# A change to a kernel

A Trainium2 kernel in raw Bass. Each change is traced through the code before it is run; then its result is given, and at the end why.

## The inputs

The reference program's inputs, by name, type and shape:

~~~text
x: float32 [100000, 64]
src: int32 [50000]
dst: int32 [50000]
edge_attr_64: float32 [50000, 64]
L0_gnn_W1: float32 [64, 64]
L0_gnn_b1: float32 [64]
L0_gnn_W2: float32 [64, 64]
L0_gnn_b2: float32 [64]
L1_gnn_deg_hist: int32 [32]
L1_gnn_W_e: float32 [64, 64]
L1_gnn_b_e: float32 [64]
L1_gnn_W_pre: float32 [192, 64]
L1_gnn_b_pre: float32 [64]
L1_gnn_W_post: float32 [832, 64]
L1_gnn_b_post: float32 [64]
L1_gnn_W_lin: float32 [64, 64]
L1_gnn_b_lin: float32 [64]
~~~

## The kernel

This version passes the check below. Parts that the changes do not touch are left out, as marked.

~~~python
import concourse.bass as bass
from concourse import mybir
from contextlib import ExitStack
F32, F16, BF16 = mybir.dt.float32, mybir.dt.float16, mybir.dt.bfloat16
I32, U32 = mybir.dt.int32, mybir.dt.uint32
ALU = mybir.AluOpType
ACT = mybir.ActivationFunctionType
AX = mybir.AxisListType.X
N, E, D, P = 100000, 50000, 64, 128
TILES = 4
GROUP = TILES * P
GROUPS = -(-E // GROUP)
# ... lines 13 to 19 left out
EP = GROUPS * GROUP
TAIL = (E - (GROUPS - 1) * GROUP) // TILES
DTAIL = (N - (2 * GROUPS - 1) * GROUP) // TILES
DEFAULT = EP
FAR = 1 << 20
# ... lines 25 to 29 left out
EPS = 1e-5
SYNC_WEIGHTS = 14
BINS = 32
assert GROUPS % SLOTS == 2 and 0 < DTAIL <= P and (E - (GROUPS - 1) * GROUP) % TILES == 0
def need(eng, sem, value):
    if not isinstance(value, int) or value > 0:
# ... lines 36 to 43 left out
    def link(self, ins):
        ins.then_inc(self.sem, 1)
        self.k += 1
        self.eng.wait_ge(self.sem, self.base + self.k)
# ... lines 48 to 59 left out
def before(i, s, n=1):
    back = -((s - n) // SLOTS)
    if isinstance(i, int) and i < back:
        return None
    return (i - back if back else i), (s - n) % SLOTS
def following(i, s):
    if isinstance(i, int) and (i, s) == LAST:
# ... lines 67 to 71 left out
def late(i, s):
    return isinstance(i, int) and SLOTS * i + s >= GROUPS - SLOTS
def uses(s):
    return len(range(s, GROUPS, SLOTS))
def gnn(nc, x, src, dst, edge_attr, W1, b1, W2, b2, deg_hist, W_e, b_e, W_pre, b_pre,
        W_post, b_post, W_lin, b_lin, out):
    with ExitStack() as ctx:
        def sb(name, shape, dt=F32):
            return ctx.enter_context(nc.sbuf_tensor(name, shape, dt))
        def sem(name):
            return ctx.enter_context(nc.semaphore(name))
        def each_slot(name):
            return [sem(f"{name}_{s}") for s in range(SLOTS)]
        hop1 = nc.dram_tensor("hop1", (EP + 1, D), F32).ap()
        hop2 = nc.dram_tensor("hop2", (EP + 1, D), F32).ap()
        xboth_d = nc.dram_tensor("xboth_d", (GROUPS * P, 2 * TILES * D), F32).ap()
        slots_d = nc.dram_tensor("slots_d", (EP, 1), I32).ap()
        masks_d = nc.dram_tensor("masks_d", (1, 2 * EP), BF16).ap()
        sidx_d = nc.dram_tensor("sidx_d", (EP, 1), I32).ap()
        rec_d = nc.dram_tensor("rec_d", (EP, 5), I32).ap()
        low512_d = nc.dram_tensor("low512_d", (1, EP), F16).ap()
        frec_d = nc.dram_tensor("frec_d", (EP, 3), F32).ap()
# ... lines 94 to 100 stand in the diff
        part_i = sb("part_i", [R, GROUP], I32)
        rec_all = sb("rec_all", [R, GROUP, 5], I32)
        low512_all = sb("low512_all", [R, GROUP], F16)
        frec_all = sb("frec_all", [R, GROUP, 3])
        ends = sb("ends", [1, 2, P])
        first_idx = sb("first_idx", [P, 2, SLOTS, TILES], I32)
        carry = sb("carry", [1, R + 1])
        carry_col = sb("carry_col", [R, 1])
        upper = sb("upper", [P, P])
        iota_hi = sb("iota_hi", [P, COLS], F16)
        row_of = sb("row_of", [P, CHUNKS])
        hot_lo = [sb(f"hot_lo{k}", [P, P], F16) for k in range(TILES)]
        hot_hi = [sb(f"hot_hi{k}", [P, COLS], F16) for k in range(TILES)]
# ... lines 114 to 118 left out
        eps_col = sb("eps_col", [P, 1])
        one_col = sb("one_col", [P, 1])
        sign = sb("sign", [P, 1])
        w1 = sb("w1", [D + 1, D])
        w2 = sb("w2", [D + 1, D])
        b1row = sb("b1row", [1, D])
        b1relu = sb("b1relu", [1, D])
        b2all = sb("b2all", [P, D])
        we = sb("we", [D, D])
        wcat = sb("wcat", [P, 2, D])
        wpd = sb("wpd", [D, D])
        wpdT = sb("wpdT", [D, D])
        weT = sb("weT", [D, P])
        be_col = sb("be_col", [D, 1])
        wpe2 = sb("wpe2", [D, 2, D])
        bpre2 = sb("bpre2", [P, 1])
        bias2 = sb("bias2", [P, 1])
        sbias2 = sb("sbias2", [P, 1])
        wlin = sb("wlin", [D, D])
        wpx = sb("wpx", [D, D])
        wpxT = sb("wpxT", [D, D])
        wps = sb("wps", [P, 6, D])
        wpsT = sb("wpsT", [D, 6, P])
        wsh = sb("wsh", [D, 3, 3, D])
        wsum = sb("wsum", [D, 3, D])
        wshT = sb("wshT", [D, 3, D])
        wshTx = sb("wshTx", [D, D])
        bpost_col = sb("bpost_col", [D, 1])
        blin_row = sb("blin_row", [1, D])
        brow = sb("brow", [1, 3, D])
        crow = sb("crow", [1, D])
        bias_top = sb("bias_top", [P, 1])
        wext = sb("wext", [P, 2, D])
        browc = sb("browc", [1, 3 * D])
        f_ms = sb("f_ms", [P, 3 * D])
        f_xn = sb("f_xn", [P, 3 * D])
        f_h = sb("f_h", [D + 1, 3 * D])
        w_dense = sb("w_dense", [D + 1, D])
        hist_i = sb("hist_i", [P, BINS], I32)
        hist = sb("hist", [P, BINS])
        bins = sb("bins", [P, BINS])
        logb = sb("logb", [P, BINS])
        hl = sb("hl", [P, BINS])
        avg = sb("avg", [P, 8])
        coef = sb("coef", [P, 3])
        two_col = sb("two_col", [P, 2])
        ps = ctx.enter_context(nc.psum_tensor("ps", [P, 8, 512], F32))
        s_init = sem("constants_set")
# ... lines 167 to 169 left out
        s_ld = sem("edges_loaded")
        s_wld = sem("weights_loaded")
        s_iota = sem("positions_set")
        s_dv = sem("setup_vector")
        s_pe = sem("setup_products")
        s_ac = sem("setup_scalar")
# ... lines 176 to 178 left out
        s_def = sem("defaults_stored")
        s_wrow = sem("weight_rows_moved")
        s_wready = sem("weights_ready")
        s_recready = sem("records_ready")
        s_fready = sem("degree_records_ready")
        L = []
        for layer in (1, 2):
            n = lambda t: f"{t}{layer}"
            b = {}
            b["rec"] = [sb(n(f"rec{s}_"), [P, TILES, 5], I32) for s in range(SLOTS)]
            b["xd"] = [sb(n(f"xd{s}_"), [P, HALF, D]) for s in range(SLOTS)]
            if layer == 2:
                b["slots"] = [sb(n(f"slots{s}_"), [P, TILES], I32) for s in range(SLOTS)]
                b["low512"] = [sb(n(f"low512{s}_"), [P, GROUP], F16) for s in range(SLOTS)]
            b["keep"] = [sb(n(f"kp{s}_"), [D, GROUP], BF16) for s in range(SLOTS)]
# ... lines 194 to 200 left out
            b["S"] = [sb(n(f"S{s}_"), [D + 1, GROUP]) for s in range(2)]
# ... lines 202 to 208 left out
            for t in ("rows_read", "squared", "std_ready", "h_ready", "transposed",
                      "dT_ready", "scanned", "hop_product", "dense_product", "hop_ready", "dense_ready",
                      "hot_ready", "counted" if layer == 1 else "looked_up"):
# ... lines 212 to 218 left out
        c["slots"] = [sb(f"slots3{s}", [P, TILES], I32) for s in range(SLOTS)]
        c["sidx"] = [sb(f"sidx3{s}", [P, TILES], I32) for s in range(SLOTS)]
# ... lines 221 to 231 left out
        c["r2"], c["r1"] = big[0:4], big[4:6]
        c["catT"], c["msT"] = big[10:12]
# ... lines 234 to 240 left out
        slot_i, slot_hi, slot_lo = rank.bitcast(I32), filled.bitcast(I32), incl.bitcast(I32)
# ... lines 242 to 251 left out
        def grp(ap, i, s, rows=P):
            if isinstance(i, int):
                r0 = (SLOTS * i + s) * GROUP
                return ap[r0:r0 + rows * TILES].rearrange("(p k) f -> p (k f)", k=TILES)
            return ap[bass.ds(i * (SLOTS * GROUP) + s * GROUP, rows * TILES)].rearrange("(p k) f -> p (k f)", k=TILES)
        def last(i, s):
            return isinstance(i, int) and (i, s) == LAST
        def dense_rows(ap, layer, i, s):
            full = not (layer == 2 and last(i, s))
            rows = P if full else DTAIL
            off = (layer - 1) * GROUPS * GROUP
            if isinstance(i, int):
                r0 = off + (SLOTS * i + s) * GROUP
                v = ap[r0:r0 + rows * TILES]
            else:
                v = ap[bass.ds(i * (SLOTS * GROUP) + s * GROUP + off, rows * TILES)]
            return v.rearrange("(p k) f -> p (k f)", k=TILES), rows
        def spread_row(ap, i, s, parts, n=GROUP, step=GROUP):
            if isinstance(i, int):
                at = (SLOTS * i + s) * step
                v = ap[:, at:at + n]
            else:
                v = ap[:, bass.ds(i * (SLOTS * step) + s * step, n)]
            return v.to_broadcast([parts, n])
        def both(i, s, lo, hi):
            if isinstance(i, int):
                v = xboth_d[(SLOTS * i + s) * P:(SLOTS * i + s + 1) * P]
            else:
                v = xboth_d[bass.ds(i * (SLOTS * P) + s * P, P)]
            return v[:, lo * D:hi * D]
        col = lambda v: v.rearrange("(p o) -> p o", o=1)
        row = lambda v: v.rearrange("(o f) -> o f", o=1)
# ... lines 284 to 298 stand in the diff
                  (we[:, :], W_e), (be_col[:, :], col(b_e)),
                  (wcat[0:D, :, :], twice(W_pre[D:2 * D, :])), (wpd[:, :], W_pre[0:D, :]),
                  (wpe2[:, :, :], twice(W_pre[2 * D:3 * D, :])), (bpre2[0:D, :], col(b_pre)), (bpre2[D:P, :], col(b_pre)),
                  (wlin[:, :], W_lin), (wpx[:, :], W_post[0:D, :]), (bpost_col[:, :], col(b_post)),
                  (blin_row[:, :], row(b_lin)), (hist_i[:, :], row(deg_hist).to_broadcast([P, BINS]))]
        MEAN, MIN, MAX, STD = range(4)
        post = W_post[D:13 * D, :].rearrange("(j a f) c -> a f j c", j=3, a=4)
        for q, (a0, a1) in enumerate(((MEAN, STD), (MAX, MIN))):
            wloads += [(wps[0:D, 3 * q:3 * q + 3, :], post[a0]), (wps[D:P, 3 * q:3 * q + 3, :], post[a1])]
        for a in (MEAN, MIN, MAX):
            wloads.append((wsh[:, :, a, :], post[a]))
        @block.sync
        def _(sp):
            def hold(sem, value):
                need(sp, sem, value)
                settle(sp)
            with nc.allow_non_contiguous_dma(reason="four edges on each partition, columns of a bias"):
# ... lines 316 to 322 stand in the diff
                    sp.dma_start(d, v).then_inc(s_wld, 16)
            sp.wait_ge(s_recready, 1)
            flat2 = lambda v: v.rearrange("(r c) f -> r (c f)", c=GROUP)
            for d, v in ((masks_d.rearrange("o (r c) -> (o r) c", c=2 * GROUP),
                          masks_b[:, :, :].rearrange("r m c -> r (m c)")),
                         (flat2(sidx_d), sidx_all[:, :]),
                         (flat2(rec_d), rec_all[:, :, :].rearrange("r c f -> r (c f)")),
                         (low512_d.rearrange("o (r c) -> (o r) c", c=GROUP), low512_all[:, :])):
                sp.dma_start(d, v).then_inc(s_rec, 16)
            sp.wait_ge(s_rec, 64)
            b, q = L
            flat3 = lambda t: t.rearrange("p k f -> p (k f)")
            def record(b, i, s):
# ... lines 336 to 341 left out
                sp.dma_start(flat3(b["rec"][s][:, :, :]), grp(rec_d, i, s)).then_inc(b["idx_loaded"][s], 16)
            def inputs(b, i, s):
                layer = 1 if b is L[0] else 2
                hold(b["dense_ready"], (SLOTS * i + s) - SLOTS + 1)
                hold(b["scanned"], (SLOTS * i + s) - SLOTS + 1)
                v, r = dense_rows(x, layer, i, s)
                sp.dma_start(flat3(b["x8"][s][0:r, TILES:2 * TILES, :]), v).then_inc(b["inputs_loaded"][s], 16)
                sp.dma_start(b["keep"][s][:, :], spread_row(masks_d, i, s, D, GROUP, 2 * GROUP)).then_inc(
                    b["inputs_loaded"][s], 16)
            def save_rows(b, i, s):
                hold(b["rows_gathered"][s], TILES * 16 * (i + 1))
                hold(b["ends_gathered"][s], HALF * 16 * (i + 1))
                if b is L[0]:
                    sp.dma_start(both(i, s, 0, TILES), flat3(b["x8"][s][:, 0:TILES, :])).then_inc(
                        b["rows_saved"][s], 16)
                    sp.dma_start(both(i, s, TILES, TILES + HALF), flat3(b["xd"][s][:, :, :])).then_inc(
                        b["rows_saved"][s], 16)
                else:
                    sp.dma_start(grp(slots_d, i, s), b["slots"][s][:, :]).then_inc(b["rows_saved"][s], 16)
                    sp.dma_start(both(i, s, TILES + HALF, 2 * TILES), flat3(b["xd"][s][:, :, :])).then_inc(
                        b["rows_saved"][s], 16)
            def save_results(b, i, s):
# ... lines 364 to 367 left out
                sp.dma_start(v, flat3(b["o"][s][0:r, :, :])).then_inc(b["dense_stored"][s], 16)
                sp.dma_start(grp(hop1 if b is L[0] else hop2, i, s), flat3(b["z"][s][:, :, :])).then_inc(
# ... lines 370 to 378 left out
            def look(i, s):
                hold(q["hot_ready"], (SLOTS * i + s) - SLOTS + 1)
                sp.dma_start(q["low512"][s][:, :], spread_row(low512_d, i, s, P)).then_inc(q["idx_loaded"][s], 16)
                record(q, i, s)
            turns(sp, step1, 9, SAVE)
# ... lines 384 to 394 left out
            def step2(i, s):
                if not (isinstance(i, int) and i == 0):
# ... lines 397 to 399 left out
            turns(sp, step2, 9)
            after_last(lambda i, s: inputs(q, i, s), GATHER)
            sp.wait_ge(s_fready, 6)
            sp.dma_start(frec_d.rearrange("(r c) f -> r (c f)", c=GROUP),
                         frec_all[:, :, :].rearrange("r c f -> r (c f)")).then_inc(s_rec, 16)
            def slots3(i, s):
                hold(c["hop2_gathered"][s], 64 * i)
                sp.dma_start(c["slots"][s][:, :], grp(slots_d, i, s)).then_inc(c["idx_loaded"][s], 16)
            def early3(i, s):
                hold(c["summed"], (SLOTS * i + s) - SLOTS + 1)
                sp.dma_start(flat3(c["x8"][s][:, :, :]), both(i, s, 0, 2 * TILES)).then_inc(c["inputs_loaded"][s], 16)
                hold(c["scanned"], 2 * (SLOTS * i + s - SLOTS + 1))
                sp.dma_start(c["masks"][s][:, :, :].rearrange("p m c -> p (m c)"),
                             spread_row(masks_d, i, s, P, 2 * GROUP, 2 * GROUP)).then_inc(c["inputs_loaded"][s], 16)
            for s in range(SLOTS):
                sp.wait_ge(q["rows_saved"][s], 32)
# ... lines 416 to 420 left out
            for s in range(SLOTS):
                sp.wait_ge(b["rows_saved"][s], 32 * uses(s))
                sp.wait_ge(q["rows_saved"][s], 32 * uses(s))
            for s in range(SLOTS):
                early3(0, s)
            for s in range(SLOTS):
                sp.wait_ge(q["hop_stored"][s], 16 * uses(s))
            sp.wait_ge(s_rec, 80)
            def degrees(i, s):
                hold(c["out_ready"], (SLOTS * i + s) - SLOTS + 1)
                sp.dma_start(c["frec"][s][:, :, :].rearrange("p k f -> p (k f)"),
                             grp(frec_d, i, s)).then_inc(c["degrees_loaded"][s], 16)
            def targets(i, s):
                hold(c["out_stored"][s], 64 * i)
                sp.dma_start(c["sidx"][s][:, :], grp(sidx_d, i, s)).then_inc(c["target_loaded"][s], 16)
            def step3(i, s):
                if not (isinstance(i, int) and i == 0):
# ... lines 438 to 440 left out
                sp.dma_start(flat3(c["y8"][s][:, TILES:2 * TILES, :]), grp(hop2, i, s)).then_inc(c["inputs_loaded"][s], 16)
                hold(c["catT_done"], (SLOTS * i + s) - 1)
                rows = TAIL if last(i, s) else P
                sp.dma_start(c["cat"][s % 2][0:rows, :, D:2 * D],
                             grp(edge_attr, i, s, rows).rearrange("p (k f) -> p k f", f=D)).then_inc(
                                 c["inputs_loaded"][s], 16)
                if before(i, s, SCAN):
                    degrees(*before(i, s, SCAN))
                if before(i, s, FINISH):
                    targets(*before(i, s, FINISH))
            turns(sp, step3, 9)
            after_last(degrees, SCAN)
            after_last(targets, FINISH)
            for s in range(SLOTS):
                sp.wait_ge(c["out_stored"][s], 64 * uses(s))
        @block.gpsimd
# ... lines 457 to 463 stand in the diff
                               pattern=[[1, P]], channel_multiplier=-1).then_inc(s_ident, 1)
            pool.iota(iota_hi[:, :], pattern=[[1, COLS]], base=0, channel_multiplier=0,
                      allow_small_or_imprecise_dtypes=True).then_inc(s_iota, 1)
            pool.iota(row_of[:, :], pattern=[[P, CHUNKS]], base=0, channel_multiplier=1,
                      allow_small_or_imprecise_dtypes=True).then_inc(s_iota, 1)
            pool.iota(bins[:, :], pattern=[[1, BINS]], base=1, channel_multiplier=0,
                      allow_small_or_imprecise_dtypes=True).then_inc(s_iota, 1)
            def gather(dest, table, index, done):
                pool.indirect_dma_start(dest, None, table, bass.IndirectOffsetOnAxis(ap=index.bitcast(U32), axis=0)
                                        ).then_inc(done, 16)
            def scatter(table, index, source, done):
                pool.indirect_dma_start(table, bass.IndirectOffsetOnAxis(ap=index.bitcast(U32), axis=0), source,
                                        None, bounds_check=N - 1, oob_is_err=False).then_inc(done, 16)
            b, q = L
            def ends(b, i, s, at):
                for k in range(HALF):
                    index = first_idx[:, 1, s, at + k:at + k + 1] if isinstance(i, int) and i == 0 else (
                        b["rec"][s][:, at + k, 1:2])
                    gather(b["xd"][s][:, k, :], x, index, b["ends_gathered"][s])
            def step1(i, s):
                if isinstance(i, int) and i == 0:
# ... lines 485 to 490 left out
                for k in range(TILES):
                    index = first_idx[:, 0, s, k:k + 1] if isinstance(i, int) and i == 0 else b["rec"][s][:, k, 0:1]
                    gather(b["x8"][s][:, k, :], x, index, b["rows_gathered"][s])
                if not late(i, s):
                    ends(b, i, s, 0)
            turns(pool, step1, last=SLOTS)
            after_last(lambda i, s: ends(b, i, s, 0), SLOTS)
            for s in range(SLOTS):
                ends(q, 0, s, HALF)
            for s in range(SLOTS):
                pool.wait_ge(b["hop_stored"][s], 16 * uses(s))
            pool.wait_ge(s_def, 32)
            def rows2(i, s):
# ... lines 504 to 507 left out
                if not late(i, s) and not (isinstance(i, int) and i == 0):
                    ends(q, i, s, HALF)
                pool.wait_ge(q["slots_found"], SLOTS * i + s + 1)
                settle(pool)
                for k in range(TILES):
                    gather(q["x8"][s][:, k, :], hop1, q["slots"][s][:, k:k + 1], q["rows_gathered"][s])
            turns(pool, rows2, last=SLOTS)
            after_last(lambda i, s: ends(q, i, s, HALF), SLOTS)
# ... lines 516 to 527 left out
            def step3(i, s):
# ... lines 529 to 531 left out
                for k in range(TILES):
                    gather(c["y8"][s][:, k, :], hop2, c["slots"][s][:, k:k + 1], c["hop2_gathered"][s])
# ... lines 534 to 538 left out
        def _(pe):
            pe.wait_ge(s_ident, 2)
            pe.wait_ge(s_iota, 1)
# ... lines 542 to 551 left out
            ins.then_inc(s_pe, 1)
            pe.wait_ge(s_dv, 1)
            for j in range(3):
                mm(ps[0:D, 3, j * D:(j + 1) * D], wsum[:, j, :], wpdT[:, :])
            mm(ps[:, 4, 0:1], wpe2[:, :, :].rearrange("p a f -> p (a f)"), be_col[:, :])
            mm(ps[:, 4, 64:128], weT[:, :], wpe2[:, 0, :])
            for j in range(3):
                mm(ps[:, 5, j * D:(j + 1) * D], wpsT[:, j, :], wlin[:, :])
            for j in range(3):
                mm(ps[:, 6, j * D:(j + 1) * D], wpsT[:, 3 + j, :], wlin[:, :])
            mm(ps[0:1, 7, 0:D], bpost_col[:, :], wlin[:, :]).then_inc(s_pe, 1)
            pe.wait_ge(s_dv, 2)
            mm(ps[0:D, 0, 0:D], wshTx[:, :], wlin[:, :])
            for j in range(1, 3):
                mm(ps[0:D, 0, j * D:(j + 1) * D], wshT[:, j, :], wlin[:, :])
            mm(ps[0:D, 1, 0:D], wpxT[:, :], wlin[:, :])
            for j in range(3):
                mm(ps[0:1, 2, 0:D], coef[:, j:j + 1], f_ms[:, j * D:(j + 1) * D], start=j == 0, stop=j == 2)
            mm(ps[0:1, 6, 0:3 * D], bias_top[:, :], f_ms[:, :], stop=False)
            mm(ps[0:1, 6, 0:3 * D], sbias2[:, :], f_xn[:, :], start=False).then_inc(s_pe, 1)
            pe.wait_ge(s_dv, 3)
            T(ps[0:1, 3, 0:R], cnt[:, GROUP - 1:GROUP], ident[0:R, 0:R])
# ... lines 574 to 580 stand in the diff
                pe.wait_ge(b["dT_ready"], g + 1)
                need(pe, b["dense_ready"], g)
                for k in range(TILES):
                    ins = mm(b["pO"][:, k * D:(k + 1) * D], b["dT"][s % 2][:, k * P:(k + 1) * P], w_dense[:, :])
                ins.then_inc(b["dense_product"], 1)
            def transposes(b, i, s):
                g = SLOTS * i + s
                pe.wait_ge(b["h_ready"], g + 1)
                if b is L[1]:
                    pe.wait_ge(b["rows_gathered"][s], TILES * 16 * (i + 1))
                need(pe, b["dT_ready"], g)
                need(pe, b["scanned"], g - 1)
                settle(pe)
# ... lines 594 to 607 left out
            def count(i, s, tiles):
                g = SLOTS * i + s
                for k in tiles:
                    pe.wait_ge(L[0]["hot_ready"], TILES * g + k + 1)
                    for h in range(2):
                        ins = mm(pCount[:, h, :], hot_lo[k][:, :], hot_hi[k][:, h * BANK:(h + 1) * BANK],
                                 start=isinstance(i, int) and g + k == 0, stop=last(i, s) and k == TILES - 1)
# ... lines 615 to 639 left out
            for h in range(2):
                mm(ps[:, 6 + h, 0:BANK], upper[:, :], counts[:, h * BANK:(h + 1) * BANK])
                ins = mm(ps[:, 4 + h, 0:BANK], ones[:, 0:P], counts[:, h * BANK:(h + 1) * BANK])
# ... lines 643 to 670 left out
            def finals(i, s):
# ... lines 672 to 675 left out
                for k in range(TILES):
                    mm(pF[:, k, 0:3 * D], c["r2"][s][:, k:GROUP:TILES], f_xn[:, :], stop=False)
                    mm(pF[:, k, 0:D], ident[:, :], c["x2"][s][:, TILES + k, :], start=False, stop=False)
                    mm(pF[:, k, 0:3 * D], c["hdT"][s][:, k * P:(k + 1) * P], f_h[:, :], start=False, stop=False)
                    ins = mm(pF[:, k, 0:3 * D], c["msT"][:, k * P:(k + 1) * P], f_ms[:, :], start=False)
# ... lines 681 to 688 left out
            def step3(i, s):
# ... lines 690 to 707 left out
                pe.wait_ge(c["catT_ready"], g + 1)
                need(pe, c["scanned"], 2 * g)
                mm(pC[:, :], wcat[:, :, :].rearrange("p a f -> p (a f)"), c["catT"][:, :]).then_inc(c["msg_done"], 1)
                mm(pX[:, :], wext[:, :, :].rearrange("p a f -> p (a f)"), c["catT"][:, :]).then_inc(c["ext_done"], 1)
            turns(pe, step3, 9)
            finals(*divmod(GROUPS - 3, SLOTS))
            spread_transposes(*divmod(GROUPS - 2, SLOTS))
            back(*LAST)
            finals(*divmod(GROUPS - 2, SLOTS))
            spread_transposes(*LAST)
            finals(*LAST)
        @block.scalar
# ... lines 720 to 739 stand in the diff
                for k in range(lo, 2 * TILES):
                    ins = A(b["sq"][:, k, :], b["xc"][:, k, :], ACT.Square, accum_out=b["st"][:, 1, k:k + 1])
                ins.then_inc(b["squared"], 1)
                act.wait_ge(b["squared"], g + 1)
                A(b["st"][:, 2, lo:], b["st"][:, 1, lo:], ACT.Sqrt, bias=eps_col[:, :],
                  scale=1.0 / D).then_inc(b["std_ready"], 1)
                between()
            def roots(b, lo, g, between=None):
                act.wait_ge(b["rows_read"], g + 1)
                A(b["sq"][:, lo:, :], b["xc"][:, lo:, :], ACT.Square).then_inc(b["squared"], 1)
                if between:
                    between()
                act.wait_ge(b["sumsq_ready"], g + 1)
                A(b["st"][:, 2, lo:], b["st"][:, 1, lo:], ACT.Sqrt, bias=eps_col[:, :],
                  scale=1.0 / D).then_inc(b["std_ready"], 1)
            for layer in (1, 2):
                b = L[layer - 1]
                def stores(i, s):
                    g = SLOTS * i + s
                    act.wait_ge(b["hop_product"], g + 1)
                    need(act, b["hop_stored"][s], 16 * i)
                    A(flat3(b["z"][s][:, :, :]), b["pZ"][:, 0:TILES * D],
                      ACT.Relu if layer == 1 else ACT.Copy).then_inc(b["hop_ready"], 1)
# ... lines 763 to 768 stand in the diff
                    if layer == 2 and isinstance(i, int) and SLOTS * i + s == 2:
                        act.wait_ge(s_fready, 1)
                        A(logd[:, :], deg[:, :], ACT.Ln, bias=one_col[0:R, :]).then_inc(s_ac, 1)
                def evacuate(i, s):
                    g = SLOTS * i + s
                    act.wait_ge(b["transposed"], g + 1)
                    need(act, b["dense_product"], g - 1)
                    A(b["dT"][s % 2][0:D, :], b["pD"][0:D, :], ACT.Copy).then_inc(b["dT_ready"], 1)
                turns(act, step, 9)
                evacuate(*LAST)
                after_last(stores, RESULT + 1)
            def scaled(i, s):
# ... lines 781 to 816 left out
                    scaled(*before(i, s, SCAN))
                act.wait_ge(c["hdT_done"], g + 1)
                need(act, c["final_done"], g - SLOTS + 1)
                A(c["hdT"][s][0:D, :], pH[0:D, :], ACT.Copy).then_inc(c["hdT_ready"], 1)
            def rest(i, s):
                spread_root(i, s)
                spread_out(i, s)
            turns(act, step3, 9)
            sums_in(*LAST)
            rest(*divmod(GROUPS - 2, SLOTS))
            scaled(*LAST)
            rest(*LAST)
# ... lines 829 to 841 stand in the diff
            V.memset(coef[:, :], 0.0)
            V.memset(brow[:, :, :], 0.0)
            V.memset(bias_top[:, :], 0.0)
            for b in L:
                for s in range(2):
                    V.memset(b["dT"][s % 2][D:D + 1, :], 1.0)
                    V.memset(b["S"][s % 2][D:D + 1, :], 1.0)
            chain = Order(dve, s_wready, 0)
# ... lines 850 to 856 stand in the diff
            V.tensor_scalar(masks_b[:, 1, :], keep[:, :], -1.0, -LOW, ALU.add, ALU.mult)
            V.tensor_copy(rec_all[:, :, 0], srci[:, :])
            V.tensor_scalar(rec_all[:, :, 1], dsti[:, :], float(N - 1), None, ALU.min)
            V.scalar_tensor_tensor(sidx_all[:, :], same_next[:, :], float(FAR), dsti[:, :], ALU.mult, ALU.add)
            rec_f = rec_all[:, :, :].bitcast(F32)
            link(V.tensor_scalar(part_i[:, :], dsti[:, :], P - 1, None, ALU.bitwise_and))
            link(V.tensor_copy(rec_f[:, :, 2], part_i[:, :]))
            link(V.tensor_scalar(part_i[:, :], dsti[:, :], P.bit_length() - 1, None, ALU.logical_shift_right))
            link(V.tensor_copy(rec_f[:, :, 3], part_i[:, :]))
            link(V.tensor_scalar(part_i[:, :], srci[:, :], P * CHUNKS - 1, None, ALU.bitwise_and))
            link(V.tensor_copy(low512_all[:, :], part_i[:, :]))
            link(V.tensor_scalar(part_i[:, :], srci[:, :], (P * CHUNKS).bit_length() - 1, None,
# ... lines 869 to 923 stand in the diff
                    V.scalar_tensor_tensor(deg[:, :], whole[:, :], carry_col[:, :], cnt[:, :], ALU.mult,
                                           ALU.add).then_inc(s_fready, 1)
                elif n <= 4:
                    dve.wait_ge(s_fready, 1)
                    V.reciprocal(frec_all[:, part, 0], deg[:, part])
                elif n <= 8:
                    dve.wait_ge(s_ac, 4)
                    V.reciprocal(rlogd[:, part], logd[:, part]).then_inc(s_fready, 1)
                elif n == 9:
                    dve.wait_ge(s_fready, 5)
                    V.tensor_scalar(frec_all[:, :, 1], logd[:, :], avg[0:R, 4:5], None, ALU.mult)
                    V.tensor_scalar(frec_all[:, :, 2], rlogd[:, :], avg[0:R, 3:4], None, ALU.mult).then_inc(s_fready, 1)
            def wide(t, n):
                return t.rearrange("p (k o) -> p k o", o=1).to_broadcast([P, n, D])
            def moments(o, b, rows, lo, n, g, first=None, second=None):
                hi = lo + n
                o.link(V.tensor_reduce(b["st"][:, 0, lo:hi], rows, AX, ALU.add))
                need(dve, b["squared" if b is not c else "sumsq_ready"], g)
                V.scalar_tensor_tensor(b["xc"][:, lo:hi, :], wide(b["st"][:, 0, lo:hi], n), -1.0 / D, rows,
                                       ALU.mult, ALU.add).then_inc(b["rows_read"], 1)
                if first:
                    first()
                if b is c:
                    dve.wait_ge(b["squared"], g + 1)
                    V.tensor_reduce(b["st"][:, 1, lo:hi], b["sq"][:, lo:hi, :], AX, ALU.add).then_inc(
# ... lines 949 to 952 left out
                o.link(V.reciprocal(b["st"][:, 3, lo:hi], b["st"][:, 2, lo:hi]))
            def scan12(b, i, s):
# ... lines 955 to 960 left out
                V.tensor_tensor_scan(b["S"][s % 2][0:D, :], b["keep"][s][:, :], b["pT"][s % 2][0:D, :], state,
                                     ALU.mult, ALU.add).then_inc(b["scanned"], 1)
            def dense12(b, i, s):
# ... lines 964 to 966 left out
                V.tensor_tensor(b["o"][s][:, :, :], b["pO"][:, 0:TILES * D].rearrange("p (k f) -> p k f", f=D),
                                b["x8"][s][:, TILES:2 * TILES, :], ALU.add).then_inc(b["dense_ready"], 1)
            def biased(b, i, s):
                dve.wait_ge(b["inputs_loaded"][s], 32 * i + 32)
                dx = b["x8"][s][:, TILES:2 * TILES, :]
                V.tensor_tensor(dx, dx, b2all[:, :].rearrange("p (o f) -> p o f", o=1).to_broadcast([P, TILES, D]),
                                ALU.add).then_inc(biased_rows, 1)
# ... lines 974 to 991 left out
            def find(i, s):
# ... lines 993 to 999 left out
                need(dve, q["slots_found"], g)
                for k in range(TILES):
                    pick = V.scalar_tensor_tensor(pFound[:, k, 0:WIDE], iota_hi[:, 0:WIDE],
                                                  q["rec"][s][:, k, 4:5].bitcast(F32), pFound[:, k, 0:WIDE],
                                                  ALU.is_equal, ALU.mult, accum_out=slot_f[:, k:k + 1])
                fo.link(pick)
                V.tensor_copy(q["slots"][s][:, :], slot_f[:, :]).then_inc(q["slots_found"], 1)
                fo.end()
            fo = Order(dve, find_order, 1)
            for layer in (1, 2):
                b = L[layer - 1]
                o = Order(dve, norm_order, 2, 2 * GROUPS * (layer - 1))
# ... lines 1012 to 1017 stand in the diff
                    dve.wait_ge(biased_rows, g + 1 + GROUPS * (layer - 1))
                    if layer == 1:
                        dve.wait_ge(b["rows_gathered"][s], TILES * 16 * (i + 1))
                    early, late = range(0, HALF), range(HALF, TILES)
                    def first():
                        if before(i, s, RESULT):
                            scan12(b, *before(i, s, RESULT))
                        if layer == 1:
                            one_hots(i, s, early)
                    def second():
                        if before(i, s, RESULT):
                            dense12(b, *before(i, s, RESULT))
                        if layer == 1:
# ... lines 1031 to 1035 left out
                    V.scalar_tensor_tensor(b["h8"][s % 2][:, lo:lo + n, :], b["xc"][:, lo:lo + n, :], 0.0,
                                           wide(b["st"][:, 3, lo:lo + n], n), ALU.max, ALU.mult).then_inc(
                                               b["h_ready"], 1)
                    o.end()
                def step2(i, s):
# ... lines 1041 to 1045 left out
                    if isinstance(i, int) and SLOTS * i + s >= GROW:
                        degrees(SLOTS * i + s - GROW)
                if layer == 1:
# ... lines 1049 to 1061 left out
                    for h in range(2):
                        state = incl[:, BANK - 1:BANK] if h else 0.0
                        cols = slice(h * BANK, (h + 1) * BANK)
                        to.link(V.tensor_tensor_scan(incl[:, cols], ones[:, cols], ps[:, 4 + h, 0:BANK], state,
                                                     ALU.mult, ALU.add))
                    to.link(V.tensor_tensor(halves(rank), halves(incl), ps[:, 4:6, 0:BANK], ALU.subtract))
                    to.link(V.scalar_tensor_tensor(halves(incl), halves(rank), -1.0 - DEFAULT, ps[:, 6:8, 0:BANK],
                                                   ALU.add, ALU.add))
                    to.link(V.tensor_tensor(counts, incl, filled, ALU.mult))
                    to.link(V.tensor_scalar(slot_i, counts, float(DEFAULT), None, ALU.add))
# ... lines 1072 to 1087 left out
            def spread(i, s):
# ... lines 1089 to 1094 left out
                V.tensor_scalar(c["var"][s % 2][:, :, :], c["m2"][:, :, :], 0.0, EPS, ALU.max, ALU.add).then_inc(
                    c["var_ready"], 1)
                oc.end()
            def scan_sums(i, s):
# ... lines 1099 to 1103 left out
                V.tensor_tensor_scan(c["r1"][s % 2][:, :], c["masks"][s][:, 0, :], pC[:, :],
                                     c["r1"][1 - s % 2][:, GROUP - 1:GROUP] if before(i, s) else 0.0,
                                     ALU.mult, ALU.add).then_inc(c["scanned"], 1)
            def scan_extremes(i, s):
# ... lines 1108 to 1110 left out
                V.tensor_tensor_scan(c["r2"][s][:, :], c["masks"][s][:, 1, :], pX[:, :],
                                     c["r2"][s - 1][:, GROUP - 1:GROUP] if before(i, s) else LOW,
                                     ALU.add, ALU.max).then_inc(c["scanned"], 1)
            def final(i, s):
# ... lines 1115 to 1119 left out
                od.link(V.tensor_tensor(c["t1"][:, :, :], pF[:, :, 2 * D:3 * D],
                                        c["frec"][s][:, :, 2:3].to_broadcast([P, TILES, D]), ALU.mult))
                for k in range(TILES):
                    ins = V.scalar_tensor_tensor(c["t2"][:, k, :], pF[:, k, D:2 * D], c["frec"][s][:, k, 1:2],
                                                 c["t1"][:, k, :], ALU.mult, ALU.add)
                od.link(ins)
                V.tensor_tensor(c["o"][s][:, :, :], pF[:, :, 0:D], c["t2"][:, :, :], ALU.add).then_inc(
                    c["out_ready"], 1)
                od.end()
            def step3(i, s):
# ... lines 1130 to 1134 left out
                V.tensor_tensor(c["x2"][s][:, :, :], c["x8"][s][:, :, :], c["y8"][s][:, :, :], ALU.add).then_inc(
# ... lines 1136 to 1145 left out
                V.scalar_tensor_tensor(c["cat"][s % 2][:, :, 0:D], c["xc"][:, 0:TILES, :], 0.0,
                                       wide(c["st"][:, 3, 0:TILES], TILES), ALU.max, ALU.mult)
                V.scalar_tensor_tensor(c["hd"][s % 2][:, :, :], c["xc"][:, TILES:, :], 0.0,
                                       wide(c["st"][:, 3, TILES:], TILES), ALU.max, ALU.mult).then_inc(c["h_ready"], 1)
# ... lines 1150 to 1159 left out
_INS = ['x', 'src', 'dst', 'edge_attr_64', 'L0_gnn_W1', 'L0_gnn_b1', 'L0_gnn_W2', 'L0_gnn_b2', 'L1_gnn_deg_hist',
# ... lines 1161 to 1177 left out
~~~

## The check

Each version is built for the chip and then run in the instruction-level simulator with its race detector on. The run must end, and the outputs must be finite and agree with the reference within bounds. A version can fail by a data race, a semaphore race, a deadlock, NaN or inf, wrong values, a read of memory that it has not written, or a refusal by the build. The simulator fills memory that was never written with NaN and refuses most reads of bytes that still belong to an earlier tile.

## Change 1, to the kernel above

~~~diff
--- before.py
+++ after.py
@@ -94,7 +94,9 @@
         R = GROUPS
         big = [sb(f"big{n}", [P, GROUP]) for n in range(12)]
         cnt, whole, deg, logd, rlogd, keep, same_next = (t[0:R, :] for t in big[0:7])
-        dsti, nexti, previ, srci = (t[0:R, :].bitcast(I32) for t in big[8:12])
+        halo = sb("halo", [R, GROUP + 2], I32)
+        previ, dsti, nexti = (halo[:, n:n + GROUP] for n in range(3))
+        srci = big[11][0:R, :].bitcast(I32)
         masks_b = sb("masks_b", [R, 2, GROUP], BF16)
         ones = sb("ones", [P, COLS])
         sidx_all = sb("sidx_all", [R, GROUP], I32)
@@ -284,15 +286,10 @@
         loads = []
         full = (R - 1) * GROUP
         flat = lambda v: v.rearrange("(r c) -> r c", c=GROUP)
-        loads += [(dsti[0:R - 1, :], flat(dst[0:full])),
-                  (dsti[R - 1:R, 0:E - full], row(dst[full:E])),
-                  (nexti[0:R - 1, :], flat(dst[1:full + 1])),
-                  (nexti[R - 1:R, 0:E - full - 1], row(dst[full + 1:E])),
-                  (previ[0:1, 1:GROUP], row(dst[0:GROUP - 1])),
-                  (previ[1:R - 1, :], flat(dst[GROUP - 1:full - 1])),
-                  (previ[R - 1:R, 0:E - full + 1], row(dst[full - 1:E])),
-                  (srci[0:R - 1, :], flat(src[0:full])),
-                  (srci[R - 1:R, 0:E - full], row(src[full:E]))]
+        overlapping = bass.AP(tensor=dst.tensor, offset=dst.offset + GROUP - 1, ap=[[GROUP, R - 2], [1, GROUP + 2]])
+        loads += [(halo[1:R - 1, :], overlapping), (halo[0:1, 1:GROUP + 2], row(dst[0:GROUP + 1])),
+                  (halo[R - 1:R, 0:E - full + 1], row(dst[full - 1:E]))]
+        src_loads = [(srci[0:R - 1, :], flat(src[0:full])), (srci[R - 1:R, 0:E - full], row(src[full:E]))]
         twice = lambda v: v.rearrange("f (o c) -> f o c", o=1).to_broadcast([D, 2, D])
         wloads = [(w1[0:D, :], W1), (w1[D:D + 1, :], row(b1)), (w2[0:D, :], W2), (w2[D:D + 1, :], row(b2)),
                   (b1row[:, :], row(b1)), (b2all[:, :], row(b2).to_broadcast([P, D])),
@@ -316,7 +313,7 @@
                 for n, v in enumerate((src, dst)):
                     sp.dma_start(first_idx[:, n, :, :], v[0:SLOTS * GROUP].rearrange(
                         "(g p k) -> p g k", p=P, k=TILES)).then_inc(s_first, 16)
-                sp.wait_ge(s_init, 4)
+                sp.wait_ge(s_init, 2)
                 for d, v in loads:
                     sp.dma_start(d, v).then_inc(s_ld, 16)
                 for d, v in wloads[:SYNC_WEIGHTS]:
@@ -457,7 +454,7 @@
         def _(pool):
             pool.memset(ident[:, :], 0.0).then_inc(s_ident0, 1)
             pool.wait_ge(s_ident0, 1)
-            pool.wait_ge(s_init, 5)
+            pool.wait_ge(s_init, 4)
             pool.affine_select(out=ident[:, :], in_=ident[:, :], compare_op=ALU.not_equal, fill=1.0, base=0,
                                pattern=[[-1, P]], channel_multiplier=1).then_inc(s_ident, 1)
             pool.affine_select(out=upper[:, :], in_=ones[:, 0:P], compare_op=ALU.is_ge, fill=0.0, base=0,
@@ -574,7 +571,7 @@
             T(ps[0:1, 4, 0:R], whole[:, GROUP - 1:GROUP], ident[0:R, 0:R]).then_inc(s_pe, 1)
             pe.wait_ge(s_dv, 4)
             T(ps[0:R, 5, 0:1], carry[0:1, 0:R], ident[0:1, 0:1]).then_inc(s_pe, 1)
-            pe.wait_ge(s_dv, 5)
+            pe.wait_ge(s_dv, 6)
             pe.wait_ge(s_wrow, 32)
             def dense_product(b, i, s):
                 g = SLOTS * i + s
@@ -720,20 +717,23 @@
         def _(act):
             A = nc.scalar.activation
             with nc.allow_non_contiguous_dma(reason="columns of a bias"):
-                act.wait_ge(s_ld, 16 * len(loads))
+                act.wait_ge(s_init, 3)
+                for d, v in src_loads:
+                    act.dma_start(d, v).then_inc(s_ld, 16)
                 for d, v in wloads[SYNC_WEIGHTS:]:
                     act.dma_start(d, v).then_inc(s_wld, 16)
-            act.wait_ge(s_init, 4)
+            act.wait_ge(s_init, 5)
             act.wait_ge(s_iota, 3)
             A(logb[:, :], bins[:, :], ACT.Ln).then_inc(s_ac, 1)
             A(two_col[:, 0:1], one_col[:, :], ACT.Ln, bias=one_col[:, :]).then_inc(s_ac, 1)
             A(two_col[:, 1:2], one_col[:, :], ACT.Sqrt, bias=eps_col[:, :], scale=0.0).then_inc(s_ac, 1)
-            act.wait_ge(s_dv, 2)
-            act.dma_start(hop1[DEFAULT:DEFAULT + 1, :], b1relu[:, :]).then_inc(s_def, 16)
-            act.dma_start(hop2[DEFAULT:DEFAULT + 1, :], b2all[0:1, :]).then_inc(s_def, 16)
-            act.wait_ge(s_dv, 5)
-            act.dma_start(f_h[D:D + 1, :], browc[:, :]).then_inc(s_wrow, 16)
-            act.dma_start(w_dense[D:D + 1, :], crow[:, :]).then_inc(s_wrow, 16)
+            def weight_rows():
+                act.wait_ge(s_dv, 2)
+                act.dma_start(hop1[DEFAULT:DEFAULT + 1, :], b1relu[:, :]).then_inc(s_def, 16)
+                act.dma_start(hop2[DEFAULT:DEFAULT + 1, :], b2all[0:1, :]).then_inc(s_def, 16)
+                act.wait_ge(s_dv, 5)
+                act.dma_start(f_h[D:D + 1, :], browc[:, :]).then_inc(s_wrow, 16)
+                act.dma_start(w_dense[D:D + 1, :], crow[:, :]).then_inc(s_wrow, 16)
             flat3 = lambda t: t.rearrange("p k f -> p (k f)")
             def sums_of_squares(b, lo, g, between):
                 act.wait_ge(b["rows_read"], g + 1)
@@ -763,6 +763,8 @@
                 def step(i, s):
                     g = SLOTS * i + s
                     lo = 0 if layer == 1 else TILES
+                    if layer == 1 and isinstance(i, int) and g == 1:
+                        weight_rows()
                     sums_of_squares(b, lo, g, lambda: evacuate(*before(i, s)) if before(i, s) else None)
                     if before(i, s, RESULT + 1):
                         stores(*before(i, s, RESULT + 1))
@@ -829,13 +831,13 @@
         @block.vector
         def _(dve):
             V = nc.vector
-            V.memset(dsti[:, :], FAR).then_inc(s_init, 1)
-            V.memset(nexti[:, :], FAR).then_inc(s_init, 1)
-            V.memset(previ[:, :], -1).then_inc(s_init, 1)
-            V.memset(one_col[:, :], 1.0)
-            V.memset(eps_col[:, :], EPS)
+            V.memset(halo[:, :], FAR).then_inc(s_init, 1)
+            dve.wait_ge(s_init, 1)
+            V.memset(halo[0:1, 0:1], -1).then_inc(s_init, 1)
             V.memset(srci[:, :], 0).then_inc(s_init, 1)
             V.memset(ones[:, :], 1.0).then_inc(s_init, 1)
+            V.memset(one_col[:, :], 1.0)
+            V.memset(eps_col[:, :], EPS).then_inc(s_init, 1)
             V.memset(sign[0:D, :], 1.0)
             V.memset(sign[D:P, :], -1.0)
             V.memset(weT[:, 0:D], 0.0)
@@ -850,7 +852,7 @@
             chain.begin(0)
             link = chain.link
             link(V.memset(carry[:, :], 0.0))
-            dve.wait_ge(s_ld, 16 * len(loads))
+            dve.wait_ge(s_ld, 16 * (len(loads) + len(src_loads)))
             link(V.tensor_tensor(keep[:, :], dsti[:, :], previ[:, :], ALU.is_equal))
             link(V.tensor_tensor(same_next[:, :], dsti[:, :], nexti[:, :], ALU.is_equal))
             V.tensor_copy(masks_b[:, 0, :], keep[:, :])
@@ -869,55 +871,58 @@
                                  ALU.logical_shift_right))
             V.tensor_copy(rec_f[:, :, 4], part_i[:, :]).then_inc(s_recready, 1)
             dve.wait_ge(s_wld, 16 * len(wloads))
-            dve.wait_ge(s_pe, 1)
-            V.tensor_copy(weT[:, D:P], ps[0:D, 0, 0:D])
-            V.tensor_copy(wpdT[:, :], ps[0:D, 0, D:2 * D])
-            V.tensor_copy(wpxT[:, :], ps[0:D, 0, 2 * D:3 * D])
-            V.tensor_copy(wpsT[:, 0:3, :].rearrange("p a f -> p (a f)"), ps[0:D, 1, 0:3 * P])
-            V.tensor_copy(wpsT[:, 3:6, :].rearrange("p a f -> p (a f)"), ps[0:D, 2, 0:3 * P])
-            link(V.tensor_tensor(wsum[:, :, :], wsh[:, :, MEAN, :], wsh[:, :, MIN, :], ALU.add))
-            V.tensor_tensor(wsum[:, :, :], wsum[:, :, :], wsh[:, :, MAX, :], ALU.add).then_inc(s_dv, 1)
-            dve.wait_ge(s_ac, 3)
-            link(V.tensor_copy(hist[:, :], hist_i[:, :]))
-            link(V.tensor_tensor(hl[:, :], hist[:, :], logb[:, :], ALU.mult))
-            link(V.tensor_reduce(avg[:, 0:1], hl[:, :], AX, ALU.add))
-            link(V.tensor_reduce(avg[:, 1:2], hist[:, :], AX, ALU.add))
-            link(V.reciprocal(avg[:, 2:3], avg[:, 1:2]))
-            link(V.tensor_tensor(avg[:, 3:4], avg[:, 0:1], avg[:, 2:3], ALU.mult))
-            link(V.reciprocal(avg[:, 4:5], avg[:, 3:4]))
-            link(V.reciprocal(avg[:, 5:6], two_col[:, 0:1]))
-            link(V.tensor_copy(coef[D:P, 0:1], two_col[D:P, 1:2]))
-            link(V.tensor_tensor(avg[:, 6:7], two_col[:, 0:1], avg[:, 4:5], ALU.mult))
-            link(V.tensor_tensor(avg[:, 7:8], avg[:, 3:4], avg[:, 5:6], ALU.mult))
-            link(V.tensor_tensor(coef[D:P, 1:2], avg[D:P, 6:7], two_col[D:P, 1:2], ALU.mult))
-            link(V.tensor_tensor(coef[D:P, 2:3], avg[D:P, 7:8], two_col[D:P, 1:2], ALU.mult))
-            dve.wait_ge(s_pe, 2)
-            V.tensor_copy(wshT[:, :, :].rearrange("p a f -> p (a f)"), ps[0:D, 3, 0:3 * D])
-            V.tensor_tensor(wshTx[:, :], ps[0:D, 3, 0:D], wpxT[:, :], ALU.add)
-            link(V.tensor_tensor(bias2[:, :], ps[:, 4, 0:1], bpre2[:, :], ALU.add))
-            V.tensor_tensor(sbias2[:, :], bias2[:, :], sign[:, :], ALU.mult)
-            for a in range(2):
-                V.tensor_copy(wcat[D:P, a, :], ps[D:P, 4, D:2 * D])
-            V.tensor_copy(bias_top[0:D, :], bias2[0:D, :])
-            link(V.tensor_copy(f_ms[:, :], ps[:, 5, 0:3 * D]))
-            V.tensor_copy(wext[:, 0, :], wcat[:, 0, :])
-            V.tensor_scalar(wext[:, 1, :], wcat[:, 1, :], -1.0, None, ALU.mult)
-            V.tensor_scalar(f_xn[:, :], ps[:, 6, 0:3 * D], sign[:, :], None, ALU.mult)
-            V.tensor_scalar(b1relu[:, :], b1row[:, :], 0.0, None, ALU.max)
-            V.tensor_tensor(brow[:, 0, :], ps[0:1, 7, 0:D], blin_row[:, :], ALU.add).then_inc(s_dv, 1)
-            V.tensor_tensor_scan(cnt[:, :], keep[:, :], ones[0:R, 0:GROUP], 0.0, ALU.mult, ALU.add)
-            V.tensor_tensor_scan(whole[:, :], keep[:, :], keep[:, :], 1.0, ALU.mult, ALU.mult).then_inc(s_dv, 1)
-            dve.wait_ge(s_pe, 4)
-            V.tensor_copy(ends[:, 0, 0:R], ps[0:1, 3, 0:R])
-            link(V.tensor_copy(ends[:, 1, 0:R], ps[0:1, 4, 0:R]))
-            V.tensor_tensor_scan(carry[:, 1:R + 1], ends[:, 1, 0:R], ends[:, 0, 0:R], 0.0, ALU.mult,
-                                 ALU.add).then_inc(s_dv, 1)
-            V.tensor_copy(f_h[0:D, :], ps[0:D, 0, 0:3 * D])
-            V.tensor_copy(w_dense[0:D, :], ps[0:D, 1, 0:D])
-            V.tensor_tensor(browc[:, :], ps[0:1, 6, 0:3 * D], brow[:, :, :].rearrange("o a f -> o (a f)"), ALU.add)
-            V.tensor_tensor(crow[:, :], ps[0:1, 2, 0:D], brow[:, 0, :], ALU.add).then_inc(s_dv, 1)
-            dve.wait_ge(s_pe, 5)
-            link(V.tensor_copy(carry_col[:, :], ps[0:R, 5, 0:1]))
+            dve.wait_ge(s_iota, 3)
+            def weights():
+                dve.wait_ge(s_pe, 1)
+                V.tensor_copy(weT[:, D:P], ps[0:D, 0, 0:D])
+                V.tensor_copy(wpdT[:, :], ps[0:D, 0, D:2 * D])
+                V.tensor_copy(wpxT[:, :], ps[0:D, 0, 2 * D:3 * D])
+                V.tensor_copy(wpsT[:, 0:3, :].rearrange("p a f -> p (a f)"), ps[0:D, 1, 0:3 * P])
+                V.tensor_copy(wpsT[:, 3:6, :].rearrange("p a f -> p (a f)"), ps[0:D, 2, 0:3 * P])
+                link(V.tensor_tensor(wsum[:, :, :], wsh[:, :, MEAN, :], wsh[:, :, MIN, :], ALU.add))
+                V.tensor_tensor(wsum[:, :, :], wsum[:, :, :], wsh[:, :, MAX, :], ALU.add).then_inc(s_dv, 1)
+                dve.wait_ge(s_ac, 3)
+                link(V.tensor_copy(hist[:, :], hist_i[:, :]))
+                link(V.tensor_tensor(hl[:, :], hist[:, :], logb[:, :], ALU.mult))
+                link(V.tensor_reduce(avg[:, 0:1], hl[:, :], AX, ALU.add))
+                link(V.tensor_reduce(avg[:, 1:2], hist[:, :], AX, ALU.add))
+                link(V.reciprocal(avg[:, 2:3], avg[:, 1:2]))
+                link(V.tensor_tensor(avg[:, 3:4], avg[:, 0:1], avg[:, 2:3], ALU.mult))
+                link(V.reciprocal(avg[:, 4:5], avg[:, 3:4]))
+                link(V.reciprocal(avg[:, 5:6], two_col[:, 0:1]))
+                link(V.tensor_copy(coef[D:P, 0:1], two_col[D:P, 1:2]))
+                link(V.tensor_tensor(avg[:, 6:7], two_col[:, 0:1], avg[:, 4:5], ALU.mult))
+                link(V.tensor_tensor(avg[:, 7:8], avg[:, 3:4], avg[:, 5:6], ALU.mult))
+                link(V.tensor_tensor(coef[D:P, 1:2], avg[D:P, 6:7], two_col[D:P, 1:2], ALU.mult))
+                link(V.tensor_tensor(coef[D:P, 2:3], avg[D:P, 7:8], two_col[D:P, 1:2], ALU.mult))
+                dve.wait_ge(s_pe, 2)
+                V.tensor_copy(wshT[:, :, :].rearrange("p a f -> p (a f)"), ps[0:D, 3, 0:3 * D])
+                V.tensor_tensor(wshTx[:, :], ps[0:D, 3, 0:D], wpxT[:, :], ALU.add)
+                link(V.tensor_tensor(bias2[:, :], ps[:, 4, 0:1], bpre2[:, :], ALU.add))
+                V.tensor_tensor(sbias2[:, :], bias2[:, :], sign[:, :], ALU.mult)
+                for a in range(2):
+                    V.tensor_copy(wcat[D:P, a, :], ps[D:P, 4, D:2 * D])
+                V.tensor_copy(bias_top[0:D, :], bias2[0:D, :])
+                link(V.tensor_copy(f_ms[:, :], ps[:, 5, 0:3 * D]))
+                V.tensor_copy(wext[:, 0, :], wcat[:, 0, :])
+                V.tensor_scalar(wext[:, 1, :], wcat[:, 1, :], -1.0, None, ALU.mult)
+                V.tensor_scalar(f_xn[:, :], ps[:, 6, 0:3 * D], sign[:, :], None, ALU.mult)
+                V.tensor_scalar(b1relu[:, :], b1row[:, :], 0.0, None, ALU.max)
+                V.tensor_tensor(brow[:, 0, :], ps[0:1, 7, 0:D], blin_row[:, :], ALU.add).then_inc(s_dv, 1)
+                V.tensor_tensor_scan(cnt[:, :], keep[:, :], ones[0:R, 0:GROUP], 0.0, ALU.mult, ALU.add)
+                V.tensor_tensor_scan(whole[:, :], keep[:, :], keep[:, :], 1.0, ALU.mult, ALU.mult).then_inc(s_dv, 1)
+                dve.wait_ge(s_pe, 4)
+                V.tensor_copy(ends[:, 0, 0:R], ps[0:1, 3, 0:R])
+                link(V.tensor_copy(ends[:, 1, 0:R], ps[0:1, 4, 0:R]))
+                V.tensor_tensor_scan(carry[:, 1:R + 1], ends[:, 1, 0:R], ends[:, 0, 0:R], 0.0, ALU.mult,
+                                     ALU.add).then_inc(s_dv, 1)
+                V.tensor_copy(f_h[0:D, :], ps[0:D, 0, 0:3 * D])
+                V.tensor_copy(w_dense[0:D, :], ps[0:D, 1, 0:D])
+                V.tensor_tensor(browc[:, :], ps[0:1, 6, 0:3 * D], brow[:, :, :].rearrange("o a f -> o (a f)"), ALU.add)
+                V.tensor_tensor(crow[:, :], ps[0:1, 2, 0:D], brow[:, 0, :], ALU.add).then_inc(s_dv, 1)
+                dve.wait_ge(s_pe, 5)
+                V.tensor_copy(carry_col[:, :], ps[0:R, 5, 0:1]).then_inc(s_dv, 1)
+                dve.wait_ge(s_dv, 6)
             def degrees(n):
                 part = slice(GROUP // 4 * ((n - 1) % 4), GROUP // 4 * ((n - 1) % 4 + 1))
                 if n == 0:
@@ -1012,6 +1017,8 @@
                 lo, n = (0, 2 * TILES) if layer == 1 else (TILES, TILES)
                 def grow(i, s):
                     g = SLOTS * i + s
+                    if layer == 1 and isinstance(i, int) and g == 1:
+                        weights()
                     o.begin(g)
                     if not before(i, s):
                         biased(b, i, s)
~~~

### Trace

1. Hunks in order.
   - `previ, dsti, nexti` become three shifted views of a new `halo` [R, 514] I32; `srci` stays on `big[11]`.
   - Nine loads become three for `halo`, plus two `src_loads`.
   - SP waits `s_init` 2 instead of 4.
   - Pool waits `s_init` 4 instead of 5.
   - PE waits `s_dv` 6 instead of 5.
   - ACT issues `src_loads` after `s_init` 3, waits 5 later, and moves its `s_dv` waits and four row DMAs into `weight_rows`.
   - ACT calls `weight_rows` at layer 1, g = 1.
   - DVE memsets are reordered.
   - DVE waits for all `s_ld`, then for `s_iota` 3; the weight setup becomes `weights()`, ending in `s_dv` 6.
   - DVE calls `weights()` in `grow` at layer 1, g = 1.

2. Constants: GROUP = 512, GROUPS = R = 98, full = 97 * 512 = 49664, E - full = 336. `c["r2"] = big[0:4]`, indexed by s, agrees with SLOTS = 4, and 98 % 4 = 2 as asserted. Thus g = 1 is (0, 1).

3. Are the halo addresses right?
   - For row r in 1..96, the source begins at 511 + (r - 1) * 512 = 512r - 1, with 514 elements: previous, 512 own, next. Row 96 ends at element 49664, inside E.
   - Row 0 fills columns 1..513 from `dst[0:513]`; column 0 holds -1.
   - Row 97 gets 337 elements from `dst[49663:50000]`; columns 337..513 keep FAR.
   Every byte is memset or loaded, so no unwritten read arises.

4. Does the padding change meaning? Previously `previ` was -1 beyond the loaded part, so keep was 0 there. Now at row 97, edge 336 compares FAR with dst[49999] and gives 0, while edges 337..511 compare FAR with FAR and give 1.
   - Those 175 padding edges form one run after the last real edge. Forward scans cannot carry their values back into real edges, and no group follows.
   - `sidx_all` is dst plus a multiple of FAR, hence at least 1048576, above `bounds_check=N - 1`, so scatter drops it.
   - The one-hot high index is FAR >> 7 = 8192, above a 784-wide `iota_hi`.
   - `carry[:, R]` takes the last row's end, but the transpose reads `carry[0:1, 0:R]`.
   - Padding degrees grow to at most 175, still positive, so logarithm and reciprocals stay finite.
   The values differ, but only in rows that no output receives.

5. Are the `s_init` thresholds matched to writes? The increments are halo 1, halo[0,0] 2, srci 3, ones 4, eps_col 5.
   - `dve.wait_ge(s_init, 1)` orders the two overlapping halo memsets.
   - Of the buffers that these increments cover, SP at 2 loads halo only. ACT at 3 loads srci.
   - Pool at 4 reads `ones`.
   - ACT at 5 reads `one_col` and `eps_col`; `one_col` is written just before the `eps_col` instruction that posts 5, on DVE's strict FIFO queue.
   All consumers lie behind their writers.

6. Could `s_ld` pass early with two issuing queues? Increments total 3 * 16 + 2 * 16 = 80, and the printed DVE wait is 16 * (3 + 2) = 80. The Trainium skill's DMA page warns that intermediate values do not identify which transfer landed; this wait requires the full sum. ACT's removed wait guarded no buffer that its weight DMAs read: they go from HBM to weight tiles, whose printed memsets touch other regions.

7. DVE now reaches g = 0 before `weights()`. What did the moved waits protect?
   - `s_wld` stays outside, covering `b2all` for `biased`.
   - The old `s_ac` 3 wait implied `s_iota` 3, needed by one-hots; `dve.wait_ge(s_iota, 3)` replaces it.
   - `eps_col` is behind ACT's own wait.
   - `before(0, 0, n)` with n >= 1 is None, so no `scan12`, `dense12` or `evacuate` runs at g = 0.

8. Does a cycle form? At g = 0 DVE posts `rows_read`; ACT posts `squared`, then `std_ready`; DVE finishes `h_ready` = 1. PE meanwhile sits in setup and is needed by neither on the printed lines.
   - At g = 1 DVE enters `weights()` before `o.begin(1)`. `s_pe` 1 needs loads and constants; `s_ac` 3 was posted by ACT before its loop.
   - Then s_dv 1 -> s_pe 2 -> s_dv 2 and 3 -> s_pe 4 -> s_dv 4 and 5 -> s_pe 5 -> s_dv 6. ACT supplies nothing inside that exchange.
   - ACT, finished with g = 0, enters `weight_rows`, passes `s_dv` 2 and 5, and sends the rows for `s_wrow` 32.
   - PE passes `s_dv` 6 and `s_wrow` 32, then performs transposes of g = 0. ACT's `evacuate(0, 0)` comes after `weight_rows`, so its wait on `transposed` is met.
   - Pool's `s_def` 32 wait lies after layer 1 gathers, while gathers for g = 0 and 1 do not need it.
   The chain has no back edge. Python emits `weights()` once, since g = 1 occurs once with integer i in layer 1.

9. Do setup products meet loop use of PSUM? PE enters its loop only after `s_dv` 6, posted by the last setup read, `ps[0:R, 5, 0:1]`. The printed g = 0 work on DVE uses `st`, `xc`, `h8`, `x8` and hot tiles. The definition of `b["sq"]` stands in left-out lines; were it in PSUM, ACT's g = 0 squares could overlap setup banks. Nothing printed places it there.

10. Is `carry_col` ready without its old `link`? The copy posts `s_dv` 6 and `dve.wait_ge(s_dv, 6)` follows, so the read in `degrees` comes after it. Other links inside `weights()` still count on `s_wready`, separate from `norm_order`; interleaving does not alter their counts. `browc` and `crow` precede the `s_dv` 5 increment on strict FIFO, and PE's 6 covers DVE's rows of `w_dense` and `f_h`.

11. Do setup buffers survive the delay? `keep` is `big[5]`, `cnt` and `whole` `big[0:2]`; the printed reuses as `r1`, `r2` belong to phase 3. `ones` is not rewritten on printed lines. `hop1[DEFAULT]` is written later than before, but the `s_def` wait still precedes the gathers from `hop1`.

12. Operands: the new memsets and compares are int32 SBUF accesses starting at partition 0 and 4-byte offsets; the hand-built pattern is on DRAM, one contiguous 514-element run per row. `halo` adds 2056 bytes per partition; the total cannot be formed.

13. Forecast: no printed path reaches a fault. The riskiest new access is PE's loop reuse of PSUM and weight tiles after the deferred setup, closed by `pe.wait_ge(s_dv, 6)` with `pe.wait_ge(s_wrow, 32)`. The residue is the unseen home of `sq` and the space total. A pass is expected.

Verdict before the run: it passes the check (chance of passing: 78 in 100).

### Result

The version passed the check. It also gave the right result on a Trainium2 chip.

## Why change 1 passed

A near version failed with a data race:

~~~text
PsumBankConflict: PSUM bank conflict (core 0): PE WRITE(ps) and the earlier DVE READ(ps) both use PSUM bank 5, partitions 0-31, and nothing orders them: the earlier instruction is DVE instruction #93 and engine PE is only synchronized with DVE instructions through #92.
Prior Instruction I-6142 : DVE TensorCopy wait:S[setup_products]>=5 out=[dt.float32@carry_col_set:[[1, 98], [1, 1]]] in=[dt.float32@ps_set+2560:[[4096, 98], [1, 1]]]  update:S[weights_ready]++1
[cut]
~~~

From that version to this one:

~~~diff
--- before.py
+++ after.py
@@ -572,5 +572,5 @@
             pe.wait_ge(s_dv, 4)
             T(ps[0:R, 5, 0:1], carry[0:1, 0:R], ident[0:1, 0:1]).then_inc(s_pe, 1)
-            pe.wait_ge(s_dv, 5)
+            pe.wait_ge(s_dv, 6)
             pe.wait_ge(s_wrow, 32)
             def dense_product(b, i, s):
@@ -922,5 +922,6 @@
                 V.tensor_tensor(crow[:, :], ps[0:1, 2, 0:D], brow[:, 0, :], ALU.add).then_inc(s_dv, 1)
                 dve.wait_ge(s_pe, 5)
-                link(V.tensor_copy(carry_col[:, :], ps[0:R, 5, 0:1]))
+                V.tensor_copy(carry_col[:, :], ps[0:R, 5, 0:1]).then_inc(s_dv, 1)
+                dve.wait_ge(s_dv, 6)
             def degrees(n):
                 part = slice(GROUP // 4 * ((n - 1) % 4), GROUP // 4 * ((n - 1) % 4 + 1))
~~~

The riskiest place is the handover from the weight setup to the loop's PE work. The last setup read of PSUM is DVE's `V.tensor_copy(carry_col[:, :], ps[0:R, 5, 0:1])`, in bank 5. In this version it posts `.then_inc(s_dv, 1)`, the sixth increment, and PE starts its loop only after `pe.wait_ge(s_dv, 6)`. So every later PE write, in whatever bank, follows that read.

The near version shows what those lines prevent. There the copy posted only `weights_ready` through `link`, on which the printed PE code does not wait, and PE waited for `s_dv` 5, posted by the `crow` instruction just before the copy. The message matches: PE is synchronized "only" through DVE #92, and the copy is #93, reading bank 5. PE wrote that bank, partitions 0-31, with nothing between. The message does not print the PE instruction, so which loop product it was is not known.

The rule comes from the message and from the Trainium skill's PSUM page: a TensorE write and a VectorE read of one bank and quadrant must be ordered by a semaphore.

The passing kernel before the change had the `link` form with `pe.wait_ge(s_dv, 5)` too. What protected it likely lay in DVE's order: the copy preceded all of DVE's loop work, on which PE's loop writes wait.

The trace in hindsight. The forecast was right. Steps 9 and 13 decided it: the loop's PSUM reuse is held by `pe.wait_ge(s_dv, 6)`, posted by the bank 5 read. Step 10 treats the same copy only as the writer of `carry_col`.

Step 8 is loose, though not wrong for ACT's turn at g = 0, in "ACT, finished with g = 0, enters `weight_rows`": `evacuate(0, 0)` belongs to g = 1's step and `stores` come later still, so only the norm part of g = 0 is finished; the absence of a cycle stands.

Steps 2 to 6 recount correctly (98 groups, 49664, 336, `s_ld` 80) except in step 4. Edges 336 to 511 of row 97 are 176 padding edges in one run, 175 of them with keep 1. The `cnt` scan gives 1 at edge 336 and 176 at edge 511, so "at most 175" is false. The degrees are still positive and finite, so that step's conclusion stands. Step 9 rested on the unseen place of `sq`, and step 12 on an unformed space total; the pass settles both for the checker, and the chip's result was right.

To carry over. When setup work that reads PSUM is moved into a loop, check that its very last read, or a later DVE compute instruction or explicit drain, posts a semaphore that PE waits for, directly or through other waits, before its first write to that read's bank and quadrant, not merely the instruction before the read.
